# A change to a kernel

A Trainium2 kernel in raw Bass. Each change is traced through the code before it is run; then its result is given, and at the end why.

## The inputs

The reference program's inputs, by name, type and shape:

~~~text
L0_attn_u: float32 [4, 1024, 256]
L0_attn_log_neg_real: float32 [64]
L0_attn_imag: float32 [64]
L0_attn_B_mat: float32 [64, 256]
L0_attn_C_mat: float32 [256, 64]
L0_attn_D: float32 [256]
L0_attn_gamma: float32 [256]
L0_attn_beta: float32 [256]
L0_ffn_gate_w: float32 [64, 256]
L0_ffn_gate_bias: float32 [64]
L0_ffn_eg_w: float32 [64, 128, 256]
L0_ffn_eu_w: float32 [64, 128, 256]
L0_ffn_ed_w: float32 [64, 256, 128]
L0_ffn_sg_w: float32 [256, 256]
L0_ffn_su_w: float32 [256, 256]
L0_ffn_sd_w: float32 [256, 256]
L1_attn_Wq: float32 [256, 1024]
L1_attn_bq: float32 [1024]
L1_attn_Wk: float32 [256, 1024]
L1_attn_bk: float32 [1024]
L1_attn_Wv: float32 [256, 1024]
L1_attn_bv: float32 [1024]
L1_attn_Wo: float32 [1024, 256]
L1_attn_bo: float32 [256]
L1_ffn_w_gate: int32 [768, 256]
L1_ffn_w_up: int32 [768, 256]
L1_ffn_w_down: int32 [256, 768]
~~~

## The kernel

This version passes the check below. Parts that the changes do not touch are left out, as marked.

~~~python
import math
from contextlib import ExitStack
import concourse.bass as bass
from concourse import mybir
ALU = mybir.AluOpType
ACT = mybir.ActivationFunctionType
AX = mybir.AxisListType
F32 = mybir.dt.float32
BF16 = mybir.dt.bfloat16
I32 = mybir.dt.int32
P = 128
BATCH, SEQ, D = 4, 1024, 256
T = BATCH * SEQ
NT = T // P
DC = D // P
NS = 64
E, GROUPS, TOPG, TOPK = 64, 8, 4, 6
EG = E // GROUPS
INTER = 128
# ... lines 20 to 26 stand in the diff
HT = HID // P
EPS = 1e-5
LOG_SEQ = 10
TWO_PI_HI, TWO_PI_MID, TWO_PI_LO = 6.28125, 0.0019350051879882812, 3.019916050561733e-07
ROUND_MAGIC = 12582912.0
INV_TWO_PI = 0.15915494309189535
def view(ap, dims, offset=0):
    return bass.AP(tensor=ap.tensor, offset=ap.offset + offset, ap=[list(ap.ap[0])] + [list(d) for d in dims])
def wait(eng, sem, value):
    if isinstance(value, int) and value <= 0:
        return
    eng.wait_ge(sem, value)
def settle(eng, sem):
    eng.sem_inc(sem, 1)
class Chain:
    def __init__(self, eng, sem):
        self.eng, self.sem, self.n = eng, sem, 0
    def __call__(self, ins):
        self.mark(ins)
        self.join()
    def mark(self, ins):
        self.n += 1
        ins.then_inc(self.sem, 1)
    def join(self):
        self.eng.wait_ge(self.sem, self.n)
class Alloc:
    def __init__(self, nc, ctx, tag):
        self.nc, self.ctx, self.tag = nc, ctx, tag
    def sb(self, name, shape, dt=F32):
        return self.ctx.enter_context(self.nc.sbuf_tensor(f"{self.tag}_{name}", shape, dt))
    def ps(self, name, shape=(P, 512), dt=F32):
        return self.ctx.enter_context(self.nc.psum_tensor(f"{self.tag}_{name}", list(shape), dt))
    def sem(self, name):
        return self.ctx.enter_context(self.nc.semaphore(f"{self.tag}_{name}"))
def tokens(ap):
    return ap.rearrange("(n p) d -> p n d", p=P)
def make_constants(nc, a, k):
    k.ident = a.sb("ident", [P, P])
# ... lines 65 to 68 left out
    k.iota_p = a.sb("iota_p", [P, 2])
    k.minus_half = a.sb("minus_half", [P, NT])
    s = a.sem("const")
    with nc.Block() as block:
        @block.gpsimd
        def _(pool):
# ... lines 75 to 82 left out
            c.mark(nc.gpsimd.affine_select(out=k.ident[:], in_=k.ident[:], compare_op=ALU.not_equal, fill=1.0,
                                           base=0, pattern=[[-1, P]], channel_multiplier=1))
            c.mark(nc.gpsimd.affine_select(out=k.upper[:], in_=k.upper[:], compare_op=ALU.is_gt, fill=0.0,
                                           base=0, pattern=[[1, P]], channel_multiplier=-1))
            c.mark(nc.gpsimd.affine_select(out=k.tri8[:], in_=k.tri8[:], compare_op=ALU.is_gt, fill=0.0,
                                           base=0, pattern=[[1, GROUPS], [-1, GROUPS]], channel_multiplier=0))
            c.mark(nc.gpsimd.affine_select(out=k.top_half[:], in_=k.top_half[:], compare_op=ALU.is_gt, fill=0.0,
                                           base=NS, pattern=[[0, 1]], channel_multiplier=-1))
            c.mark(nc.gpsimd.iota(k.iota_p[:], [[P, 2]], base=0, channel_multiplier=1,
                                  allow_small_or_imprecise_dtypes=True))
            c.join()
QUARTER = NT // 4
EARLY_TILES = 5
def scatter_tiles(nc, k, scratch, tiles):
    for n in tiles:
        for j in range(TOPK):
            nc.gpsimd.indirect_dma_start(
                scratch["slot_x"], bass.IndirectOffsetOnAxis(ap=k.slot[:, n, j:j + 1], axis=0),
                k.xn[:, n, :], None).then_inc(k.scattered, 16)
def normalise_and_route(nc, k, io, scratch):
    with ExitStack() as ctx:
        a = Alloc(nc, ctx, "rt")
        gate_wT, gate_bias = a.sb("gate_wT", [P, DC, E]), a.sb("gate_bias", [P, E])
        stats, mv, rstd = a.sb("stats", [P, NT, 6]), a.sb("mv", [P, NT, 2]), a.sb("rstd", [P, NT])
# ... lines 107 to 111 left out
        top8 = a.sb("top8", [P, NT, 8])
        small = a.sb("small", [P, QUARTER])
        blocks_i = a.sb("blocks_i", [P, E], I32)
        blocks, ends, base = (a.sb(s, [P, E]) for s in ("blocks", "ends", "base"))
        cmpe, bexp, diag = a.sb("cmpe", [P, 2, E]), a.sb("bexp", [P, 2]), a.sb("diag", [P, 2, P])
        bank = [a.ps(f"bank{i}") for i in range(8)]
        logits = [bank[q][:].rearrange("p (n e) -> p n e", e=E) for q in range(4)]
        turn = [bank[4 + i][:, 0:D].rearrange("p (c t) -> p c t", c=DC) for i in range(4)]
        cum = logits
        all_ = [bank[4 + q][:].rearrange("p (n e) -> p n e", e=E) for q in range(4)]
        block_of = bank[4][:, 0:2 * P]
        w_in, moments, pow_done, xn_done = (a.sem(s) for s in ("w_in", "moments", "pow", "xn"))
# ... lines 124 to 131 stand in the diff
            @block.sync
            def _(sp):
                def load_x(q):
                    sp.dma_start(k.x[:, tiles(q), :], tokens(io["u"])[:, tiles(q), :]).then_inc(x_in[q], 16)
                load_x(0)
                sp.dma_start(gate_wT[:], io["gate_wT"].rearrange("(c p) e -> p c e", p=P)).then_inc(w_in, 16)
                sp.dma_start(gate_bias[:], io["gate_bias"].partition_broadcast(P)).then_inc(w_in, 16)
                for q in range(1, 4):
                    load_x(q)
                sp.wait_ge(zeroed, 1)
# ... lines 142 to 148 stand in the diff
                    sp.dma_start(k.vec[half, 0:1], io["log_neg_real"]).then_inc(k.ssm_in, 16)
                    sp.dma_start(k.vec[half, 1:2], io["imag"]).then_inc(k.ssm_in, 16)
                    sp.dma_start(k.cT[half, :], io["cT"]).then_inc(k.ssm_in, 16)
                    sp.dma_start(k.bT[:, :, half], io["bT"].rearrange("(c p) n -> p c n", p=P)).then_inc(k.ssm_in, 16)
                sp.dma_start(k.skip[:], io["D"]).then_inc(k.ssm_in, 16)
                for dst, name in ((k.gamma, "gamma"), (k.beta, "beta")):
                    sp.dma_start(dst[:], io[name].partition_broadcast(P)).then_inc(k.ssm_in, 16)
                sp.dma_start(k.sgT[:], io["sgT"].rearrange("(c p) i -> p c i", p=P)).then_inc(k.ssm_in, 16)
                sp.dma_start(k.suT[:], io["suT"].rearrange("(c p) i -> p c i", p=P)).then_inc(k.ssm_in, 16)
                sp.dma_start(k.sdT[:], io["sdT"].rearrange("(c p) h -> p c h", p=P)).then_inc(k.ssm_in, 16)
# ... lines 159 to 164 stand in the diff
                nc.gpsimd.memset(view(keep[:], [[E, QUARTER]]), 0.0).then_inc(masks, 1)
                nc.gpsimd.memset(keep_t[:, :, 0], 0.0).then_inc(masks, 1)
                c = Chain(pool, pool_step)
                for q in range(4):
                    pool.wait_ge(moments, (q + 1) * QUARTER)
                    c(nc.gpsimd.tensor_scalar(rstd[:, tiles(q)], mv[:, tiles(q), 1], EPS, None, ALU.add))
                    nc.gpsimd.tensor_tensor(rstd[:, tiles(q)], rstd[:, tiles(q)], k.minus_half[:, tiles(q)], ALU.pow
                                            ).then_inc(pow_done, 1)
                pool.wait_ge(slots_done, 1)
                pool.wait_ge(k.slots_filled, 16 * FILLS)
                scatter_tiles(nc, k, scratch, range(EARLY_TILES))
                pool.wait_ge(masks, 4)
            @block.scalar
            def _(act):
                lag = QUARTER + 2
                for n in range(NT + 3):
                    if n < NT:
                        act.wait_ge(turned, n + 1)
                        nc.scalar.copy(k.xnT[:, :, n * P:(n + 1) * P], turn[n % 4]).then_inc(evacuated, 1)
# ... lines 184 to 188 left out
            def _(pe):
                def score_tile(n):
                    pe.wait_ge(evacuated, n + 1)
                    q, i = divmod(n, QUARTER)
                    for c in range(DC):
                        ins = nc.tensor.matmul(logits[q][:, i, :], k.xnT[:, c, n * P:(n + 1) * P], gate_wT[:, c, :],
                                               start=(c == 0), stop=(c == DC - 1), skip_group_check=True)
                    ins.then_inc(logit_done, 1)
                pe.wait_ge(w_in, 32)
                for n in range(NT + 2):
                    if n < NT:
                        pe.wait_ge(xn_done, n + 1)
                        wait(pe, evacuated, n - 3)
                        for c in range(DC):
                            ins = nc.tensor.transpose(turn[n % 4][:, c, :], k.xn[:, n, c * P:(c + 1) * P], k.ident[:])
                        ins.then_inc(turned, 1)
# ... lines 205 to 214 left out
            def _(dve):
                v = nc.vector
                c = Chain(dve, dve_step)
                def measure(q):
                    dve.wait_ge(x_in[q], 16)
                    for n in range(q * QUARTER, (q + 1) * QUARTER):
                        c.mark(v.bn_stats(stats[:, n, :], k.x[:, n, :]))
                    c.join()
                    for n in range(q * QUARTER, (q + 1) * QUARTER):
                        v.bn_aggr(mv[:, n, :], stats[:, n, :]).then_inc(moments, 1)
# ... lines 225 to 231 stand in the diff
                    dve.wait_ge(score_done, q + 1)
                    c(v.tensor_tensor(sc, sc, view(gate_bias[:], [[0, QUARTER], [1, E]]), ALU.add))
                    c(v.tensor_reduce(gm[:], sc.rearrange("p n (g e) -> p n g e", g=GROUPS), AX.X, ALU.max))
                    other = view(gm[:], [[GROUPS, QUARTER], [0, GROUPS], [1, GROUPS]])
                    own = view(gm[:], [[GROUPS, QUARTER], [1, GROUPS], [0, GROUPS]])
                    a4 = view(cmpa[:], [[E, QUARTER], [GROUPS, GROUPS], [1, GROUPS]])
                    b4 = view(cmpb[:], [[E, QUARTER], [GROUPS, GROUPS], [1, GROUPS]])
                    c.mark(v.tensor_tensor(a4, other, own, ALU.is_gt))
                    c(v.tensor_tensor(b4, other, own, ALU.is_equal))
                    c(v.tensor_tensor(b4, b4, view(k.tri8[:], [[0, QUARTER], [GROUPS, GROUPS], [1, GROUPS]]), ALU.mult))
# ... lines 242 to 286 left out
                c(v.tensor_tensor_scan(ends[:], k.ones[:, 0:E], blocks[:], 0.0, ALU.mult, ALU.add))
                c(v.tensor_tensor(base[:], ends[:], blocks[:], ALU.subtract))
                c(v.tensor_scalar(base[:], base[:], float(P), 1.0, ALU.mult, ALU.add))
                c(v.tensor_tensor(excl[:], excl[:], tot[:], ALU.subtract))
                for q in range(4):
                    c.mark(v.tensor_tensor(key[:, tiles(q), :], cum[q],
                                           excl[:, :, tiles(q)].rearrange("p e n -> p n e"), ALU.add))
                c.join()
                c(v.tensor_tensor(key[:], key[:], view(base[:], [[0, NT], [1, E]]), ALU.add))
                c(v.tensor_tensor(key[:], key[:], sel[:], ALU.mult))
# ... lines 297 to 302 stand in the diff
                c.join()
                c(v.tensor_reduce(bexp[:], cmpe[:], AX.X, ALU.add))
                c(v.tensor_scalar(bexp[:], bexp[:], float(E - 1), None, ALU.min))
# ... lines 306 to 313 stand in the diff
                    c(v.tensor_tensor(gt[:], gt[:], comb[:], ALU.mult))
                    c(v.tensor_reduce(k.choice_w[:, j, :], gt[:], AX.X, ALU.add))
                dve.wait_ge(widx_done, 1)
def recurrence_and_shared(nc, k, io, scratch):
    with ExitStack() as ctx:
        a = Alloc(nc, ctx, "ssm")
        bT, cT, sgT, suT, sdT, vec, skip, gamma, beta = (
            k.bT, k.cT, k.sgT, k.suT, k.sdT, k.vec, k.skip, k.gamma, k.beta)
        diag = a.sb("diag", [P, DC, P])
# ... lines 323 to 329 left out
        stats, mv, rstd = a.sb("stats", [P, NT, 6]), a.sb("mv", [P, NT, 2]), a.sb("rstd", [P, NT])
# ... lines 331 to 335 left out
        w_in, moments, scattered = k.ssm_in, a.sem("moments"), k.scattered
        dve_step, act_step, pool_step, diag_done = a.sem("dve"), a.sem("act"), a.sem("pool"), a.sem("diag")
        e_done, ang_done, trig_done = a.sem("e"), a.sem("ang"), a.sem("trig")
        z_done, z_free, hs_done, y_done = (a.sem(s) for s in ("z_done", "z_free", "hs_done", "y_done"))
        u_done, pow_done = a.sem("u_done"), a.sem("pow")
        g_done, silu_done, sh_done, sy_done, sy_free = (
            a.sem(s) for s in ("g_done", "silu", "sh_done", "sy_done", "sy_free"))
        HALF = SEQ // 512
        with nc.Block() as block:
# ... lines 345 to 347 left out
            def _(act):
                act.wait_ge(w_in, W_ALL)
                c = Chain(act, act_step)
                c(nc.scalar.activation(sv[:, 0:1], vec[:, 0:1], ACT.Exp))
                nc.scalar.activation(sv[:, 1:2], sv[:, 0:1], ACT.Exp, scale=-1.0).then_inc(e_done, 1)
# ... lines 353 to 364 left out
                for b in range(BATCH):
                    if b < BATCH - 1:
                        silu(2 * b + 2)
                    for n in range(8 * b, 8 * b + 8):
                        act.wait_ge(y_done, n + 1)
                        nc.scalar.copy(xs[:, n, :], y[n % 2][:, 0:D]).then_inc(u_done, 1)
# ... lines 371 to 373 left out
            def _(pool):
                c = Chain(pool, pool_step)
                at = EARLY_TILES
                for g, until in enumerate(ROOT_AT):
                    scatter_tiles(nc, k, scratch, range(at, until))
                    at = until
                    pool.wait_ge(moments, (g + 1) * NT // 2)
                    part = slice(g * NT // 2, (g + 1) * NT // 2)
                    c(nc.gpsimd.tensor_scalar(rstd[:, part], mv[:, part, 1], EPS, None, ALU.add))
                    nc.gpsimd.tensor_tensor(rstd[:, part], rstd[:, part], k.minus_half[:, part], ALU.pow
                                            ).then_inc(pow_done, 1)
                scatter_tiles(nc, k, scratch, range(at, NT))
                pool.wait_ge(scattered, 16 * NT * TOPK)
            @block.vector
            def _(dve):
                v = nc.vector
                c = Chain(dve, dve_step)
                dve.wait_ge(w_in, W_ALL)
# ... lines 392 to 397 left out
                def add_shared(q):
                    for n in range(4 * q, 4 * q + 4):
                        dve.wait_ge(sy_done, n + 1)
                        v.tensor_tensor(k.x[:, n, :], k.x[:, n, :], sy[n % 2][:, 0:D], ALU.add).then_inc(sy_free, 1)
                def normalise(g):
                    part = slice(g * NT // 2, (g + 1) * NT // 2)
# ... lines 404 to 468 left out
                for b in range(BATCH):
# ... lines 470 to 474 left out
                    if b >= 2:
                        dve.wait_ge(y_done, 8 * (b - 1))
# ... lines 477 to 485 left out
                    for n in range(8 * b, 8 * b + 8):
                        v.bn_aggr(mv[:, n, :], stats[:, n, :]).then_inc(moments, 1)
# ... lines 488 to 495 left out
            def _(pe):
                pe.wait_ge(w_in, W_ALL)
                def states_in(b):
                    for h in range(HALF):
                        n = b * HALF + h
                        wait(pe, z_free, n - 1)
                        for c in range(DC):
                            ins = nc.tensor.matmul(z[h][:], bT[:, c, :], k.xnT[:, c, n * 512:(n + 1) * 512],
                                                   start=(c == 0), stop=(c == DC - 1))
                        ins.then_inc(z_done, 1)
                def outputs(b):
                    pe.wait_ge(hs_done, b + 1)
                    pe.wait_ge(diag_done, DC)
                    for j in range(8):
# ... lines 510 to 512 left out
                        for h in range(DC):
                            ins = nc.tensor.matmul(y[n % 2][:, h * P:(h + 1) * P], k.xnT[:, h, n * P:(n + 1) * P],
                                                   diag[:, h, :], start=False, stop=(h == DC - 1))
                        ins.then_inc(y_done, 1)
                def up(q):
                    for i in range(NSH):
                        n = q * NSH + i
                        wait(pe, sh_done, n)
                        for dst, w in ((ups, suT), (gps, sgT)):
                            for c in range(DC):
                                ins = nc.tensor.matmul(dst[:], w[:, c, i * P:(i + 1) * P],
                                                       k.xnT[:, c, q * 512:(q + 1) * 512],
                                                       start=(c == 0), stop=(c == DC - 1))
                        ins.then_inc(g_done, 1)
# ... lines 527 to 541 left out
                for b in range(BATCH):
                    if b < BATCH - 1:
                        up(2 * b + 2)
                        states_in(b + 1)
                    outputs(b)
                    if b < BATCH - 1:
                        down(2 * b + 2)
# ... lines 549 to 572 stand in the diff
            blocks(0)
            with eng.Fori(1, TURNS) as i:
                blocks(i)
# ... lines 576 to 593 stand in the diff
                    pe.wait_ge(w_in[j], i * 16 + 16)
                    wait(pe, hid_ready, done(i, j) - 2)
                    for s in range(2):
                        for c in range(DC):
                            ins = nc.tensor.matmul(gu[j % 2][:, s, :], w[j][:, (2 * s + c) * P:(2 * s + c + 1) * P],
                                                   xT[j][:, c, :], start=(c == 0), stop=(c == DC - 1))
                    ins.then_inc(gu_done, 1)
                def down(j, i):
                    pe.wait_ge(hid_ready, done(i, j))
                    wait(pe, y_ready, done(i, j) - 2)
                    nc.tensor.matmul(yp[j % 2][:], hid[j][:], w[j][:, 2 * D:3 * D], start=True,
                                     stop=True).then_inc(y_done, 1)
# ... lines 606 to 615 left out
            def _(act):
                def blocks(i):
                    for j in range(RING + 1):
                        if j < RING:
                            act.wait_ge(gu_done, done(i, j))
                            wait(act, hid_ready, done(i, j) - RING)
                            nc.scalar.activation(gate[j][:], gu[j % 2][:, 0, :], ACT.Silu).then_inc(gate_ready, 1)
                        if j >= 1:
                            act.wait_ge(y_done, done(i, j - 1))
                            wait(act, y_out[j - 1], i * 16)
                            nc.scalar.copy(yo[j - 1][:], yp[(j - 1) % 2][:]).then_inc(y_ready, 1)
# ... lines 627 to 638 stand in the diff
                            nc.vector.tensor_tensor(hid[j - 1][:], gate[j - 1][:], gu[(j - 1) % 2][:, 1, :],
                                                    ALU.mult).then_inc(hid_ready, 1)
# ... lines 641 to 681 stand in the diff
        with nc.Block() as block:
# ... lines 683 to 702 stand in the diff
                c = Chain(dve, dve_step)
                def weights():
                    dve.wait_ge(w_in, 160)
                    for i, w in enumerate((k.wgT, k.wuT, k.wdT)):
                        v.tensor_scalar(w[:].rearrange("p c n -> p (c n)"), stage[i][:], 1.0 / 127.0, None,
                                        ALU.mult).then_inc(dequant, 1)
# ... lines 709 to 712 left out
                    c(v.tensor_copy(parts, rest[:]))
                    c.mark(v.memset(k.keep_max[:, :, 0], -3.0e38))
                    c.mark(v.memset(k.keep_min[:, :, 0], 3.0e38))
                    for row in (0, 64, 96):
                        c.mark(v.memset(k.part_rows[row:row + 1, :], 1.0))
                    c(v.tensor_tensor(rest[:], rest[:], parts, ALU.subtract))
# ... lines 719 to 742 stand in the diff
                        c.join()
                        for i in range(n + 1 - GROUP, n + 1):
                            v.bn_aggr(mv[:, i, :], stats[:, i, :]).then_inc(moments, 1)
                    if n >= GROUP + LATE and (n - LATE) % GROUP == 0:
                        normalise((n - LATE) // GROUP - 1)
                    if n == NT // 2 - 1:
                        weights()
                normalise(NT // GROUP - 1)
# ... lines 751 to 770 stand in the diff
                for i, name in enumerate(("bq", "bk", "bv")):
                    sp.dma_start(rest[:, i * HC:(i + 1) * HC], io[name].partition_broadcast(P)).then_inc(w_in, 16)
                sp.dma_start(k.wo[:], io["Wo"].rearrange("(c p) n -> p c n", p=P)).then_inc(w_in, 16)
# ... lines 774 to 787 stand in the diff
                for j in range(RING):
                    sp.wait_ge(xT_out[j], 16 * (NT // RING + (j == RING - 1)))
HU = H // 2
BLK = 16
NB = C // BLK
FRAME, FRAME_W = (C + 3) * HU, (BLK + 4) * HU
# ... lines 794 to 814 left out
def attention_and_ffn(nc, k, io, scratch):
    with ExitStack() as ctx:
# ... lines 817 to 823 left out
        xT = [a.sb(f"xT{i}", [P, DC, P]) for i in range(2)]
        x2 = a.sb("x2", [P, D])
# ... lines 826 to 833 left out
        x2_in, y_out, padded = (a.sem(s) for s in ("x2_in", "y_out", "padded"))
        xT_in = [a.sem(f"xT_in{u}") for u in range(2)]
        work_done, k_out, q_out, v_out, up_out, scanned, max_step = (
            a.sem(s) for s in ("work_done", "k_out", "q_out", "v_out", "up_out", "scanned", "max_step"))
        kp_ready, vp_ready, mult_done, sub_done, exp_done, pv_done = (
            a.sem(s) for s in ("kp", "vp", "mult", "sub", "exp", "pv"))
        num_done, den_done, log_done, inv_ready, newton = (
            a.sem(s) for s in ("num_done", "den_done", "log_done", "inv_ready", "newton"))
        silu_done, hid_done, acc_done, y_ready, settled, zeroed = (
            a.sem(s) for s in ("silu", "hid", "acc", "y_ready", "settled", "zeroed"))
# ... lines 844 to 851 left out
        def first(t):
# ... lines 853 to 859 left out
        def part(buf, c):
# ... lines 861 to 869 left out
        with nc.Block() as block:
            @block.gpsimd
            def _(pool):
                for t in (q[0], q[1], m[0], m[1]):
                    nc.gpsimd.memset(t[:, HALF:QL], 0.0).then_inc(padded, 1)
                nc.gpsimd.memset(view(pv_all[:], [[FRAME, BLK], [1, BLK * HU]]), 0.0).then_inc(padded, 1)
# ... lines 876 to 883 left out
        with nc.Block() as block:
            @block.sync
            def _(sp):
                def load(t, u):
                    if not isinstance(t, int) or t >= 2:
                        sp.wait_ge(work_done, work_use(t - 2, "U2"))
                        settle(sp, settled)
                    sp.dma_start(xT[u][:].rearrange("p c t -> p (c t)"),
                                 scratch["xT"][bass.ds(t, 1)].rearrange("o p n -> (o p) n")).then_inc(xT_in[u], 16)
# ... lines 893 to 911 left out
            def _(pool):
                def maxima(n, h, step):
                    turned = [[1, C], [C, HU]]
# ... lines 915 to 1094 left out
            def _(pe):
# ... lines 1096 to 1104 left out
                def up(u, r, s):
                    w = (wgT, wuT)[s]
                    for h in range(2):
                        tile = 2 * r + h
                        for c in range(DC):
                            ins = nc.tensor.matmul(work[:, (2 * s + h) * P:(2 * s + h + 1) * P],
# ... lines 1111 to 1114 left out
                def sum_rows(dst, buf, c):
                    a, r0, rows, width = CHUNKS[c]
                    for x in range(a * BLK + r0, a * BLK + r0 + rows):
                        for b in range(a, NB):
                            at = s_row(x) + (b - a) * P
                            ins = nc.tensor.matmul(dst[:, b * P:(b + 1) * P], buf[:, at:at + P], k.ident[:],
# ... lines 1121 to 1133 left out
                def down(t, step):
# ... lines 1135 to 1144 left out
                    for i in (2 * step - 6, 2 * step - 5):
                        ins = nc.tensor.matmul(misc[:, 0:D], attnT[:, i, :], wo[:, i, :], start=False,
                                               stop=(i == HC // P - 1))
                    if step == 6:
                        ins.then_inc(acc_done, 1)
# ... lines 1150 to 1207 left out
def lay_out_shared(k, a):
    first = {"xnT": (DC, T), "bT": (DC, P), "cT": (D,), "sgT": (DC, NSH * P), "suT": (DC, NSH * P), "sdT": (NSH, D),
# ... lines 1210 to 1214 left out
    def carve(table):
        parts, at = [], 0
        for shape in table.values():
            part = region[:, at:at + math.prod(shape)]
            at += math.prod(shape)
            parts.append(part.rearrange("p (a b) -> p a b", a=shape[0]) if len(shape) == 2 else part)
        return parts
    k.xnT, k.bT, k.cT, k.sgT, k.suT, k.sdT, k.gamma, k.beta, k.zeros, k.bu = carve(first)
    wq, wk, wv, k.wo, k.wgT, k.wuT, k.wdT, k.keep_max, k.keep_min = carve(last)
    k.wqkv = [wq, wk, wv]
    k.bias, k.part_rows = a.sb("bias", [P, 3, HC], BF16), a.sb("part_rows", [P, P], BF16)
def build(nc, io, scratch):
    k = Shared()
    with ExitStack() as outer:
        a = Alloc(nc, outer, "k")
        make_constants(nc, a, k)
# ... lines 1231 to 1240 stand in the diff
            recurrence_and_shared(nc, k, io, scratch)
            routed_experts(nc, k, io, scratch)
            combine(nc, k, io, scratch)
        attention_and_ffn(nc, k, io, scratch)
def kernel(**inputs):
    import numpy as np
# ... lines 1247 to 1254 left out
    arrays = {
# ... lines 1256 to 1262 left out
        "sgT": g[f0 + "sg_w"].T, "suT": g[f0 + "su_w"].T, "sdT": g[f0 + "sd_w"].T,
        "WqT": by_channel(g[a1 + "Wq"]), "WkT": g[a1 + "Wk"], "WvT": by_channel(g[a1 + "Wv"]),
        "Wo": by_channel(g[a1 + "Wo"].T).T,
        "bq": by_channel(g[a1 + "bq"]), "bk": g[a1 + "bk"], "bv": by_channel(g[a1 + "bv"]),
        "bo": g[a1 + "bo"],
        "wgT": g[f1 + "w_gate"].T, "wuT": g[f1 + "w_up"].T, "wdT": g[f1 + "w_down"].T,
    }
    arrays = {n: np.ascontiguousarray(v) for n, v in arrays.items()}
    nc = bacc.Bacc("TRN2", target_bir_lowering=False, num_devices=1)
    io = {n: nc.dram_tensor(n, v.shape, mybir.dt.from_np(v.dtype), kind="ExternalInput").ap()
# ... lines 1273 to 1279 stand in the diff
    return r.results[0]["out"].reshape(BATCH, SEQ, D)
~~~

## The check

Each version is built for the chip and then run in the instruction-level simulator with its race detector on. The run must end, and the outputs must be finite and agree with the reference within bounds. A version can fail by a data race, a semaphore race, a deadlock, NaN or inf, wrong values, a read of memory that it has not written, or a refusal by the build. The simulator fills memory that was never written with NaN and refuses most reads of bytes that still belong to an earlier tile.

## Change 1, to the kernel above

~~~diff
--- before.py
+++ after.py
@@ -20,7 +20,8 @@
 NSH = 2
 SLOT_BLOCKS = T * TOPK // P + E
 SLOTS = SLOT_BLOCKS * P
-FILLS, ZERO_ROW = 16, 1024
+ROW = D + 2 * TOPK
+FILLS, ZERO_ROW = 16, 4 * ROW
 H, C = 16, 64
 HC = H * C
 HID = 768
@@ -124,8 +125,10 @@
         x_in = [a.sem(f"x_in{q}") for q in range(4)]
         turned, evacuated, logit_done, score_done, zeroed = (
             a.sem(s) for s in ("turned", "evac", "logit", "score", "zeroed"))
+        tail_base = a.sb("tail_base", [P, NT, TOPK])
         masks, sel_done, cum_done, slots_done, diag_done, bexp_done, widx_done = (
             a.sem(s) for s in ("masks", "sel", "cum", "slots", "diag", "bexp", "widx"))
+        tailed = a.sem("tailed")
         dve_step, pool_step = a.sem("dve"), a.sem("pool")
         tiles = lambda q: slice(q * QUARTER, (q + 1) * QUARTER)
         with nc.Block() as block:
@@ -142,7 +145,7 @@
                 fill = scratch["slot_x"].rearrange("(q p s) d -> q p (s d)", q=FILLS, p=P)
                 for q in range(FILLS):
                     sp.dma_start(fill[q].rearrange("p (r n) -> p r n", n=ZERO_ROW),
-                                 view(k.zeros[:], [[0, SLOTS * D // (FILLS * P * ZERO_ROW)], [1, ZERO_ROW]])
+                                 view(k.zeros[:], [[0, SLOTS * ROW // (FILLS * P * ZERO_ROW)], [1, ZERO_ROW]])
                                  ).then_inc(k.slots_filled, 16)
                 for h in range(2):
                     half = slice(h * NS, (h + 1) * NS)
@@ -159,6 +162,8 @@
             @block.gpsimd
             def _(pool):
                 nc.gpsimd.memset(k.zeros[:], 0.0).then_inc(zeroed, 1)
+                nc.gpsimd.iota(tail_base[:], [[P * TOPK, NT], [1, TOPK]], base=1 - T * TOPK, channel_multiplier=TOPK,
+                               allow_small_or_imprecise_dtypes=True).then_inc(tailed, 1)
                 nc.gpsimd.memset(keep[:], 1.0).then_inc(masks, 1)
                 nc.gpsimd.memset(keep_t[:], 1.0).then_inc(masks, 1)
                 pool.wait_ge(masks, 2)
@@ -225,7 +230,7 @@
                 def normalise(q):
                     dve.wait_ge(pow_done, q + 1)
                     for n in range(q * QUARTER, (q + 1) * QUARTER):
-                        v.tensor_scalar(k.xn[:, n, :], k.x[:, n, :], mv[:, n, 0:1], rstd[:, n:n + 1],
+                        v.tensor_scalar(k.xn[:, n, 0:D], k.x[:, n, :], mv[:, n, 0:1], rstd[:, n:n + 1],
                                         ALU.subtract, ALU.mult).then_inc(xn_done, 1)
                 def select(q):
                     sc, ms, cb = score[:, tiles(q), :], key[:, tiles(q), :], comb[:, tiles(q), :]
@@ -297,6 +302,10 @@
                 for n in range(NT):
                     c.mark(v.max(top8[:, n, :], key[:, n, :]))
                 c.join()
+                dve.wait_ge(tailed, 1)
+                c.mark(v.tensor_copy(k.xn[:, :, D:D + TOPK], top8[:, :, 0:TOPK]))
+                c.mark(v.tensor_tensor(k.xn[:, :, D + TOPK:ROW], tail_base[:], top8[:, :, 0:TOPK], ALU.subtract))
+                c.join()
                 v.tensor_scalar(k.slot[:], top8[:], -1.0, None, ALU.add).then_inc(slots_done, 1)
                 for h in range(2):
                     c.mark(v.tensor_scalar(cmpe[:, h, :], ends[:], k.iota_p[:, h:h + 1], None, ALU.is_le))
@@ -306,8 +315,7 @@
                 for h in range(2):
                     v.tensor_scalar(diag[:, h, :], k.ident[:], bexp[:, h:h + 1], None, ALU.mult).then_inc(diag_done, 1)
                 dve.wait_ge(bexp_done, 1)
-                v.tensor_scalar(k.weight_row[:], block_of, float(P),
-                                k.iota_p[:, 0:1], ALU.mult, ALU.add).then_inc(widx_done, 1)
+                v.tensor_copy(k.block_expert[:], block_of).then_inc(widx_done, 1)
                 gt = score
                 for j in range(TOPK):
                     c(v.tensor_tensor(gt[:], key[:], view(top8[:], [[8, NT], [0, E]], j), ALU.is_equal))
@@ -549,24 +557,27 @@
                         up(2 * b + 3)
                         down(2 * b + 3)
 def routed_experts(nc, k, io, scratch):
-    RING = 8
+    RING, HALF_RING = 8, 4
     TURNS = SLOT_BLOCKS // RING
     with ExitStack() as ctx:
         a = Alloc(nc, ctx, "moe")
         w = [a.sb(f"w{j}", [P, 3 * D]) for j in range(RING)]
-        xr = [a.sb(f"x{j}", [P, D]) for j in range(RING)]
+        xr = a.sb("x", [P, RING, ROW])
         xT = [a.sb(f"xT{j}", [P, DC, P]) for j in range(RING)]
         gate = [a.sb(f"gate{j}", [P, P]) for j in range(RING)]
         hid = [a.sb(f"hid{j}", [P, P]) for j in range(RING)]
         yo = [a.sb(f"yo{j}", [P, D]) for j in range(RING)]
+        own = a.sb("own", [P, 2, RING])
+        hit, found = a.sb("hit", [P, RING, TOPK]), a.sb("found", [P, 2, RING])
+        row = a.sb("row", [P, RING], I32)
         tr = [a.ps(f"tr{j}", [P, DC, P]) for j in range(2)]
         gu = [a.ps(f"gu{j}", [P, 2, P]) for j in range(2)]
         yp = [a.ps(f"yp{j}", [P, D]) for j in range(2)]
         turned, xT_ready, gu_done, gate_ready, hid_ready, y_done, y_ready = (
             a.sem(s) for s in ("turned", "xT", "gu", "gate", "hid", "y_done", "y_ready"))
+        numbered, hit_done, rows_known, hit_free = (a.sem(s) for s in ("numbered", "hit", "rows_known", "hit_free"))
         w_in, x_in, y_out = ([a.sem(f"{s}{j}") for j in range(RING)] for s in ("w_in", "x_in", "y_out"))
-        weights = io["experts"]
-        sp_settled = a.sem("sp_settled")
+        sp_settled, pool_step = a.sem("sp_settled"), a.sem("pool")
         def done(i, j):
             return i * RING + (j + 1)
         def block_loop(eng, blocks):
@@ -576,18 +587,41 @@
         with nc.Block() as block:
             @block.gpsimd
             def _(pool):
-                for b in range(SLOT_BLOCKS):
-                    wait(pool, y_done, b - RING + 1)
-                    pool.indirect_dma_start(w[b % RING][:], None, weights,
-                                            bass.IndirectOffsetOnAxis(ap=k.weight_row[:, b:b + 1], axis=0)
-                                            ).then_inc(w_in[b % RING], 16)
+                c = Chain(pool, pool_step)
+                nc.gpsimd.iota(own[:, 0, :], [[P, RING]], base=1, channel_multiplier=1,
+                               allow_small_or_imprecise_dtypes=True).then_inc(numbered, 1)
+                nc.gpsimd.iota(own[:, 1, :], [[P, RING]], base=T * TOPK, channel_multiplier=1,
+                               allow_small_or_imprecise_dtypes=True).then_inc(numbered, 1)
+                pool.wait_ge(numbered, 2)
+                for i in range(TURNS):
+                    for h in range(2):
+                        part = slice(h * HALF_RING, (h + 1) * HALF_RING)
+                        pool.wait_ge(hit_done, 2 * i + h + 1)
+                        nc.gpsimd.tensor_tensor(hit[:, part, :], hit[:, part, :], xr[:, part, D + TOPK:ROW], ALU.mult
+                                                ).then_inc(rows_known, 1)
+                        pool.wait_ge(rows_known, 2 * i + h + 1)
+                        c(nc.gpsimd.tensor_tensor(hit[:, part, 0:3], hit[:, part, 0:3], hit[:, part, 3:6], ALU.add))
+                        c.mark(nc.gpsimd.tensor_tensor(found[:, 0, part], hit[:, part, 0], hit[:, part, 1], ALU.add))
+                        c(nc.gpsimd.tensor_tensor(found[:, 1, part], hit[:, part, 2], own[:, 1, part], ALU.add))
+                        c(nc.gpsimd.tensor_tensor(found[:, 0, part], found[:, 0, part], found[:, 1, part], ALU.add))
+                        c.mark(nc.gpsimd.tensor_copy(row[:, part], found[:, 0, part]))
+                        nc.gpsimd.tensor_scalar(own[:, :, part], own[:, :, part], float(RING * P), None, ALU.add
+                                                ).then_inc(hit_free, 1)
+                        c.join()
+                        for j in range(h * HALF_RING, (h + 1) * HALF_RING):
+                            pool.wait_ge(y_ready, done(i, j))
+                            pool.indirect_dma_start(scratch["picked"],
+                                                    bass.IndirectOffsetOnAxis(ap=row[:, j:j + 1], axis=0),
+                                                    yo[j][:], None).then_inc(y_out[j], 16)
+                for j in range(RING):
+                    pool.wait_ge(y_out[j], 16 * TURNS)
             @block.tensor
             def _(pe):
                 def turn(j, i):
                     pe.wait_ge(x_in[j], i * 16 + 16)
                     wait(pe, xT_ready, done(i, j) - 2)
                     for c in range(DC):
-                        ins = nc.tensor.transpose(tr[j % 2][:, c, :], xr[j][:, c * P:(c + 1) * P], k.ident[:])
+                        ins = nc.tensor.transpose(tr[j % 2][:, c, :], xr[:, j, c * P:(c + 1) * P], k.ident[:])
                     ins.then_inc(turned, 1)
                 def up(j, i):
                     pe.wait_ge(xT_ready, done(i, j))
@@ -627,12 +661,23 @@
                 block_loop(act, blocks)
             @block.vector
             def _(dve):
+                def find(i, h):
+                    part = slice(h * HALF_RING, (h + 1) * HALF_RING)
+                    if not isinstance(i, int):
+                        dve.wait_ge(hit_free, i * 2 + (h - 1))
+                    nc.vector.tensor_tensor(hit[:, part, :], xr[:, part, D:D + TOPK],
+                                            view(own[:, 0, part], [[1, HALF_RING], [0, TOPK]]), ALU.is_equal
+                                            ).then_inc(hit_done, 1)
                 def blocks(i):
+                    if isinstance(i, int):
+                        dve.wait_ge(numbered, 2)
                     for j in range(RING + 1):
                         if j < RING:
                             dve.wait_ge(turned, done(i, j))
                             wait(dve, gu_done, done(i, j) - RING)
                             nc.vector.tensor_copy(xT[j][:], tr[j % 2][:]).then_inc(xT_ready, 1)
+                        if j and j % HALF_RING == 0:
+                            find(i, j // HALF_RING - 1)
                         if j >= 1:
                             dve.wait_ge(gate_ready, done(i, j - 1))
                             wait(dve, y_done, done(i, j - 1) - RING)
@@ -641,41 +686,40 @@
                 block_loop(dve, blocks)
             @block.sync
             def _(sp):
-                blocks_of = lambda t: scratch[t].rearrange("(b p) d -> p b d", p=P)
-                def load(i, j):
-                    wait(sp, turned, done(i, j) - RING)
-                    settle(sp, sp_settled)
-                    sp.dma_start(xr[j][:].unsqueeze(1), blocks_of("slot_x")[:, bass.ds(i * RING + j, 1), :]
-                                 ).then_inc(x_in[j], 16)
-                def store(i, j):
-                    sp.wait_ge(y_ready, done(i, j))
-                    settle(sp, sp_settled)
-                    sp.dma_start(blocks_of("slot_out")[:, bass.ds(i * RING + j, 1), :], yo[j][:].unsqueeze(1)
-                                 ).then_inc(y_out[j], 16)
-                for j in range(RING):
-                    load(0, j)
-                with sp.Fori(1, TURNS) as i:
+                x_rows = scratch["slot_x"].rearrange("(b p) d -> p b d", p=P)
+                w_rows = io["experts"].rearrange("(e p) d -> p e d", p=P)
+                def load_x(i, j):
+                    if not isinstance(i, int) or i:
+                        sp.wait_ge(turned, done(i, j) - RING)
+                        sp.wait_ge(rows_known, i * 2 + (j // HALF_RING - 1))
+                        settle(sp, sp_settled)
+                    sp.dma_start(xr[:, j:j + 1, :], x_rows[:, bass.ds(i * RING + j, 1), :]).then_inc(x_in[j], 16)
+                def load_w(i, j):
+                    wait(sp, y_done, done(i, j) - RING)
+                    expert = sp.value_load(k.block_expert[0:1, bass.ds(i * RING + j, 1)], min_val=0, max_val=E - 1)
+                    sp.dma_start(w[j][:].unsqueeze(1), w_rows[:, bass.ds(expert, 1), :]).then_inc(w_in[j], 16)
+                def turn_in(i):
                     for j in range(RING):
-                        load(i, j)
-                        store(i - 1, j)
-                for j in range(RING):
-                    store(TURNS - 1, j)
-                for j in range(RING):
-                    sp.wait_ge(y_out[j], 16 * TURNS)
+                        load_x(i, j)
+                        load_w(i, j)
+                block_loop(sp, turn_in)
 def combine(nc, k, io, scratch):
     with ExitStack() as ctx:
         a = Alloc(nc, ctx, "cmb")
-        RING, GROUP, LATE = 4, 8, 2
+        RING, GROUP, LATE, DIAG = 4, 4, 2, 5
+        AFTER = GROUP + LATE + 1
         y = [a.sb(f"y{j}", [P, TOPK, D]) for j in range(RING)]
+        diag = [a.sb(f"diag{i}", [P, DIAG, P]) for i in range(3)]
         bo = a.sb("bo", [P, D])
         stats, mv, rstd = a.sb("stats", [P, NT, 6]), a.sb("mv", [P, NT, 2]), a.sb("rstd", [P, NT])
         xT = a.sb("xT", [P, RING, DC, P])
         stage = [a.sb(f"stage{i}", [P, DC * HID], I32) for i in range(3)]
         rest = a.sb("rest", [P, 3 * HC])
         tr = [a.ps(f"tr{j}", [P, DC, P]) for j in range(2)]
-        summed, moments, pow_done, xn_done, turned, evacuated, x2_done, x2_out, bo_in, w_in, dequant = (
-            a.sem(s) for s in ("summed", "moments", "pow", "xn", "turned", "evac", "x2", "x2_out", "bo_in",
-                               "w_in", "dequant"))
+        acc = [a.ps(f"acc{j}") for j in range(2)]
+        first_done, diag_ready, acc_done, summed, moments, pow_done, xn_done, turned, evacuated = (
+            a.sem(s) for s in ("first", "diag", "acc", "summed", "moments", "pow", "xn", "turned", "evac"))
+        x2_done, x2_out, bo_in, w_in, dequant = (a.sem(s) for s in ("x2", "x2_out", "bo_in", "w_in", "dequant"))
         y_in, xT_out = ([a.sem(f"{s}{j}") for j in range(RING)] for s in ("y_in", "xT_out"))
         dve_step, pool_step = a.sem("dve"), a.sem("pool")
         members = lambda g: slice(g * GROUP, (g + 1) * GROUP)
@@ -683,20 +727,11 @@
             @block.gpsimd
             def _(pool):
                 c = Chain(pool, pool_step)
-                def root(g):
+                for g in range(NT // GROUP):
                     pool.wait_ge(moments, (g + 1) * GROUP)
                     c(nc.gpsimd.tensor_scalar(rstd[:, members(g)], mv[:, members(g), 1], EPS, None, ALU.add))
                     nc.gpsimd.tensor_tensor(rstd[:, members(g)], rstd[:, members(g)], k.minus_half[:, members(g)],
                                             ALU.pow).then_inc(pow_done, 1)
-                for n in range(NT):
-                    wait(pool, summed, n - RING + 1)
-                    for j in range(TOPK):
-                        pool.indirect_dma_start(y[n % RING][:, j, :], None, scratch["slot_out"],
-                                                bass.IndirectOffsetOnAxis(ap=k.slot[:, n, j:j + 1], axis=0)
-                                                ).then_inc(y_in[n % RING], 16)
-                    if n >= GROUP + LATE and (n - LATE) % GROUP == 0:
-                        root((n - LATE) // GROUP - 1)
-                root(NT // GROUP - 1)
             @block.vector
             def _(dve):
                 v = nc.vector
@@ -719,24 +754,27 @@
                     c(v.tensor_copy(parts[64:128, :], rest[64:128, :]))
                     c(v.tensor_tensor(rest[64:128, :], rest[64:128, :], parts[64:128, :], ALU.subtract))
                     c(v.tensor_copy(parts[96:128, :], rest[96:128, :]))
+                def last_choice(n):
+                    dve.wait_ge(y_in[n % RING], 16 * (n // RING + 1))
+                    v.scalar_tensor_tensor(out=k.x[:, n, :], in0=y[n % RING][:, DIAG, :],
+                                           scalar=k.choice_w[:, DIAG, n:n + 1], in1=k.x[:, n, :],
+                                           op0=ALU.mult, op1=ALU.add).then_inc(first_done, 1)
                 def normalise(g):
                     dve.wait_ge(pow_done, g + 1)
                     for n in range(g * GROUP, (g + 1) * GROUP):
-                        v.tensor_scalar(k.xn[:, n, :], k.x[:, n, :], mv[:, n, 0:1], rstd[:, n:n + 1],
+                        v.tensor_scalar(k.xn[:, n, 0:D], k.x[:, n, :], mv[:, n, 0:1], rstd[:, n:n + 1],
                                         ALU.subtract, ALU.mult).then_inc(xn_done, 1)
                     dve.wait_ge(xn_done, (g + 1) * GROUP)
                     dve.wait_ge(bo_in, 16)
                     v.tensor_tensor(k.x[:, members(g), :], k.x[:, members(g), :],
                                     view(bo[:], [[0, GROUP], [1, D]]), ALU.add).then_inc(x2_done, 1)
+                last_choice(0)
                 for n in range(NT):
-                    dve.wait_ge(y_in[n % RING], 16 * TOPK * (n // RING + 1))
-                    for j in range(TOPK):
-                        ins = v.scalar_tensor_tensor(out=k.x[:, n, :], in0=y[n % RING][:, j, :],
-                                                     scalar=k.choice_w[:, j, n:n + 1], in1=k.x[:, n, :],
-                                                     op0=ALU.mult, op1=ALU.add)
-                        if j < TOPK - 1:
-                            c(ins)
-                    ins.then_inc(summed, 1)
+                    if n + 1 < NT:
+                        last_choice(n + 1)
+                    dve.wait_ge(first_done, n + 1)
+                    dve.wait_ge(acc_done, n + 1)
+                    v.tensor_tensor(k.x[:, n, :], k.x[:, n, :], acc[n % 2][:, 0:D], ALU.add).then_inc(summed, 1)
                     dve.wait_ge(summed, n + 1)
                     c.mark(v.bn_stats(stats[:, n, :], k.x[:, n, :]))
                     if n % GROUP == GROUP - 1:
@@ -751,20 +789,56 @@
                 dve.wait_ge(dequant, 3)
             @block.tensor
             def _(pe):
-                for n in range(NT):
-                    pe.wait_ge(xn_done, n + 1)
-                    wait(pe, evacuated, n - 1)
-                    for c in range(DC):
-                        ins = nc.tensor.transpose(tr[n % 2][:, c, :], k.xn[:, n, c * P:(c + 1) * P], k.ident[:])
-                    ins.then_inc(turned, 1)
+                for n in range(NT + AFTER):
+                    if n < NT:
+                        pe.wait_ge(y_in[n % RING], 16 * (n // RING + 1))
+                        pe.wait_ge(diag_ready, n + 1)
+                        wait(pe, summed, n - 1)
+                        for j in range(DIAG):
+                            ins = nc.tensor.matmul(acc[n % 2][:, 0:D], diag[n % 3][:, j, :], y[n % RING][:, j, :],
+                                                   start=(j == 0), stop=(j == DIAG - 1))
+                        ins.then_inc(acc_done, 1)
+                    if n >= AFTER:
+                        i = n - AFTER
+                        pe.wait_ge(xn_done, i + 1)
+                        wait(pe, evacuated, i - 1)
+                        for c in range(DC):
+                            ins = nc.tensor.transpose(tr[i % 2][:, c, :], k.xn[:, i, c * P:(c + 1) * P], k.ident[:])
+                        ins.then_inc(turned, 1)
             @block.scalar
             def _(act):
-                for n in range(NT):
-                    act.wait_ge(turned, n + 1)
-                    wait(act, xT_out[n % RING], 16 * (n // RING))
-                    nc.scalar.copy(xT[:, n % RING], tr[n % 2][:]).then_inc(evacuated, 1)
+                def weigh(n):
+                    wait(act, acc_done, n - 2)
+                    for j in range(DIAG):
+                        ins = nc.scalar.activation(diag[n % 3][:, j, :], k.ident[:], ACT.Copy,
+                                                   scale=k.choice_w[:, j, n:n + 1])
+                    ins.then_inc(diag_ready, 1)
+                weigh(0)
+                weigh(1)
+                for n in range(2, NT + AFTER):
+                    if n < NT:
+                        weigh(n)
+                    if n >= AFTER:
+                        i = n - AFTER
+                        act.wait_ge(turned, i + 1)
+                        wait(act, xT_out[i % RING], 16 * (i // RING))
+                        nc.scalar.copy(xT[:, i % RING], tr[i % 2][:]).then_inc(evacuated, 1)
             @block.sync
             def _(sp):
+                picked = scratch["picked"][0:T * TOPK, :].rearrange("(n p j) d -> n p (j d)", p=P, j=TOPK)
+                def load(n):
+                    wait(sp, summed, n - RING + 1)
+                    sp.dma_start(y[n % RING][:].rearrange("p j d -> p (j d)"), picked[n]).then_inc(y_in[n % RING], 16)
+                def store(n):
+                    sp.wait_ge(evacuated, n + 1)
+                    sp.dma_start(scratch["xT"][n], xT[:, n % RING].rearrange("p c t -> p (c t)")
+                                 ).then_inc(xT_out[n % RING], 16)
+                    if n % GROUP == GROUP - 1:
+                        sp.wait_ge(x2_done, n // GROUP + 1)
+                        sp.dma_start(tokens(scratch["x2"])[:, members(n // GROUP), :],
+                                     k.x[:, members(n // GROUP), :]).then_inc(x2_out, 16)
+                for n in range(RING):
+                    load(n)
                 sp.dma_start(bo[:], io["bo"].partition_broadcast(P)).then_inc(bo_in, 16)
                 for i, name in enumerate(("WqT", "WkT", "WvT")):
                     sp.dma_start(k.wqkv[i][:], io[name].rearrange("(c p) n -> p c n", p=P)).then_inc(w_in, 16)
@@ -774,14 +848,11 @@
                 for i, (name, c) in enumerate((("wgT", DC), ("wuT", DC), ("wdT", HT))):
                     sp.dma_start(stage[i][:].rearrange("p (c n) -> p c n", c=c),
                                  io[name].rearrange("(c p) n -> p c n", p=P)).then_inc(w_in, 16)
-                for n in range(NT):
-                    sp.wait_ge(evacuated, n + 1)
-                    sp.dma_start(scratch["xT"][n], xT[:, n % RING].rearrange("p c t -> p (c t)")
-                                 ).then_inc(xT_out[n % RING], 16)
-                    if n % GROUP == GROUP - 1:
-                        sp.wait_ge(x2_done, n // GROUP + 1)
-                        sp.dma_start(tokens(scratch["x2"])[:, members(n // GROUP), :],
-                                     k.x[:, members(n // GROUP), :]).then_inc(x2_out, 16)
+                for n in range(RING, NT + AFTER + 1):
+                    if n < NT:
+                        load(n)
+                    if n >= AFTER + 1:
+                        store(n - AFTER - 1)
                 sp.dma_start(scratch["xT"][NT], xT[:, RING - 1].rearrange("p c t -> p (c t)")
                              ).then_inc(xT_out[RING - 1], 16)
                 sp.wait_ge(x2_out, 16 * NT // GROUP)
@@ -1231,10 +1302,10 @@
         lay_out_shared(k, a)
         with ExitStack() as early:
             b = Alloc(nc, early, "e")
-            k.x, k.xn = b.sb("x", [P, NT, D]), b.sb("xn", [P, NT, D])
+            k.x, k.xn = b.sb("x", [P, NT, D]), b.sb("xn", [P, NT, ROW])
             k.slot = b.sb("slot", [P, NT, 8], I32)
             k.choice_w = b.sb("choice_w", [P, TOPK, NT])
-            k.weight_row = b.sb("weight_row", [P, SLOT_BLOCKS], I32)
+            k.block_expert = b.sb("block_expert", [P, SLOT_BLOCKS], I32)
             k.vec, k.skip = b.sb("vec", [P, 2]), b.sb("skip", [P, DC])
             k.slots_filled, k.scattered, k.ssm_in = b.sem("slots_filled"), b.sem("scattered"), b.sem("ssm_in")
             normalise_and_route(nc, k, io, scratch)
@@ -1273,7 +1344,7 @@
           for n, v in arrays.items()}
     io["out"] = nc.dram_tensor("out", (T, D), F32, kind="ExternalOutput").ap()
     scratch = {n: nc.dram_tensor(n, shape, F32).ap() for n, shape in (
-        ("slot_x", (SLOTS, D)), ("slot_out", (SLOTS, D)), ("x2", (T, D)),
+        ("slot_x", (SLOTS, ROW)), ("picked", (T * TOPK + SLOTS, D)), ("x2", (T, D)),
         ("xT", (NT + 1, P, D)))}
     build(nc, io, scratch)
     r = run_bass_kernel_spmd(nc, [arrays], core_ids=[0])
~~~

### Trace

1. The hunks in order:
   - `ROW` = 256+12 = 268 and `ZERO_ROW` = 1072.
   - Routing gains `tail_base` and `tailed`, a fill of `slot_x` by `ROW`, an iota, `xn[..., 0:D]`, two tail writes into `k.xn`, and `k.block_expert` in place of `weight_row`.
   - Experts: `xr` becomes one tile. `own`, `hit`, `found`, `row` and the semaphores `numbered`, `hit`, `rows_known`, `hit_free` are new. Pool scatters `yo` to `picked`; SP loads x and w, w by `value_load`.
   - Combine: GROUP 4, AFTER 7, `diag` ×3, `acc` ×2. PE sums five choices, DVE adds the sixth, and SP loads `picked`.
   - Build: `k.xn` is widened, and the scratch shapes change.

2. Fill sizes. SLOT_BLOCKS = 192+64 = 256 and SLOTS = 32768. 32768·268/(16·128·1072) = 4 exactly, and one partition takes 16 rows·268 = 4288 = 4·1072. The declared size of `k.zeros` is in lines left out. Pool still fills it before `zeroed`, and `pool.wait_ge(k.slots_filled, 16 * FILLS)` precedes the scatters.

3. Tail arithmetic. `tail_base` = 1−24576+6t+j with t = 128n+p. `top8` holds slot+1, so the second tail is 6t+j−24576−slot. `own[:,0]` = slot+1 and `own[:,1]` = 24576+slot. One of the six columns hits, and hit·tail+own1 = 6t+j. In an empty slot all tails are 0, `own` ≥ 1 never hits, and the row is 24576+slot ≤ 57343, inside `picked` with 57344 rows. All numbers are exact in fp32.

4. Are the tails in `k.xn` before a scatter? `dve.wait_ge(tailed, 1)` follows the join over `max`. Both writes are marked and joined before `slots_done`, on which Pool waits. PE reads only columns 0 to 255 of `xn`. Closed.

5. `block_expert` is a PSUM-to-int32 copy of `block_of`, 256 wide, with values clamped to 63. `widx_done` is awaited in that block, and the SP reads come in a later block. The old row number was expert·128+p, so `"(e p) d -> p e d"` selects the same weights.

6. SP reuse of x.
   - At i=0 no wait is needed. At i=1, j=0 it waits `turned` ≥ 1 and `rows_known` ≥ 1; j=4 waits `rows_known` ≥ 2. At i=31, j=7 it waits 62.
   - Pool increments once per half, on the multiply that reads the second tail; DVE's read of the first tail precedes it through `hit_done`. The transposes are covered by `turned`.
   - `load_w` waits `y_done` ≥ done(i,j)−8, the down matmul that last read this w.

7. The hit buffers.
   - DVE's find(0,0) runs at j=4 after `turned` ≥ 5, so x 0 to 3 have landed. find(0,1) runs at j=8.
   - For i=1, `hit_free` ≥ 1 and then ≥ 2, matching one increment per half. Pool's reads of `hit` are joined before the `own` update that raises `hit_free`.
   - Pool's next read of `own[:,1]` is behind `hit_done`, which DVE raised after `hit_free`. `numbered` ≥ 2 covers the first use on both engines.

8. Is `row` rewritten too early? In turn i Pool copies into `row[:, part]` while the scatter of turn i−1 used it as its index.
   - No direct wait on `y_out` stands before that copy. ACT's `wait(act, y_out[j - 1], i * 16)` orders only some columns ahead of find(i,h), so data completion of columns 2 and 3 need not be known.
   - The Trainium skill's DMA page says that descriptors of a GpSimd DMA are generated on the Q7 cores. The index is thus consumed by Pool's own descriptor generation, not by the later data movement.
   - The next copy is four scatters, another half and several semaphore round trips later on that queue. The GPSIMD page warns that Pool instructions do not hold cores against each other, so this is not fully closed. If a checker assigned the index read to the transfer's completion, this would be a race.

9. Pool scatter of `yo`: it waits `y_ready` ≥ done(i,j), and ACT overwrites `yo` only after `y_out`. Every real row 6t+j is written once, and dummy rows are distinct. The final waits of 16·32 close before the block ends, so `picked` is complete for combine.

10. Does the expert loop deadlock? SP at (1,0) needs `rows_known` 1 from find(0,0), which needs only turn-0 loads. Pool (0,0) then waits y_ready 1 to 4, which turn 0 supplies. SP at (1,4) needs `rows_known` 2, from find(0,1) before the last hid. PE's own block order is left out; no printed wait goes forward a turn.

11. Combine, first trips.
    - load(0..3) are free; load(4) waits `summed` ≥ 1, so tile 0's matmuls and `last_choice` are finished.
    - ACT weigh(3) waits `acc_done` ≥ 1, freeing `diag[0]`. PE at n=2 waits `summed` ≥ 1, freeing `acc[0]`. DVE issues last_choice(n+1), then waits `first_done` and `acc_done` for n.

12. Combine, middle. DVE normalises group 0 at n=6, and PE first transposes at n=7 after acc(7). acc(7) needs load(7), issued at SP n=7, ahead of store(0) at n=8. ACT at n=7 does weigh(7) before its copy. Group g is normalised at 4g+6 and needed at 4g+7. The last cases are normalise(7) after n=31, PE i=28 at n=35 and SP store(31) at n=39. No cycle is found.

13. Operands: ACT Copy with a `[P,1]` scale is an ordinary pointer scale. `acc` takes 256 fp32 in a 2 KiB tile, two tiles, so DVE's read and PE's next write are in different banks. Off-diagonal zeros multiply finite rows. `k.xn` grows 1536 bytes, `diag` adds 7680, `xr` 384 and `tail_base` 768; the total cannot be formed because region sizes are hidden.

14. Counts: `x2_out` is 8 stores = 128 = 16·32/4, and `xT_out` is unchanged at 8 per slot plus one. `bo_in` is loaded before SP enters its waiting loop.

15. Weighing: every new exchange but one has a closing wait. The riskiest access is the rewrite of `row`, rested on Pool consuming the indices before its later copy, with `c.join()` closing the forward direction. Unseen space totals come next. A pass is forecast, with a data race on `row` as the main alternative.

Verdict before the run: it passes the check (chance of passing: 66 in 100).

### Result

The version failed with a data race.

~~~text
RaceCondition: Single-core race (core 0)
WRITE(moe_row) without proper synchronization with prior op READ(moe_row) that updates moe_y_out1 to 16, but this WRITE only waited on moe_y_out1 >= 0.
Prior Instruction I-2475 :  PL DMACopy out=[dt.float32@picked_set:[[256, 57344], [1, 256]]] in=[dt.float32@moe_yo1_set:[[256, 128], [1, 256]], dt.int32@moe_row_set+1:[[8, 128], [1, 1]], R[Pool_last_index_2473]] queue=qPoolDynamic mode=Copy oob_is_err=True cce_op=AluOpType.bypass single_packet=False ant_dge_precooked=False  update:S[moe_y_out1]+=16
Current Instruction I-2523 :  PL TensorCopy wait:S[moe_pool]>=14 out=[dt.int32@moe_row_set:[[8, 128], [1, 4]]] in=[dt.float32@moe_found_set:[[16, 128], [1, 4]]]  update:S[moe_pool]++1
~~~

## Trying a fix

Step 8 found this. Copy I-2523 rewrites `row` in turn 1 while turn 0's scatter I-2475 holds its index read until `moe_y_out1` reaches 16. Pool must wait for 16·i on all four `y_out` of the half before copying, since ACT's waits cover only some columns.

~~~diff
--- before.py
+++ after.py
@@ -605,4 +605,6 @@
                         c(nc.gpsimd.tensor_tensor(found[:, 1, part], hit[:, part, 2], own[:, 1, part], ALU.add))
                         c(nc.gpsimd.tensor_tensor(found[:, 0, part], found[:, 0, part], found[:, 1, part], ALU.add))
+                        for j in range(h * HALF_RING, (h + 1) * HALF_RING):
+                            wait(pool, y_out[j], 16 * i)
                         c.mark(nc.gpsimd.tensor_copy(row[:, part], found[:, 0, part]))
                         nc.gpsimd.tensor_scalar(own[:, :, part], own[:, :, part], float(RING * P), None, ALU.add
~~~

In turn i each `y_out[j]` has received exactly i scatters, so 16·i means that every earlier index read of the half is complete. The awaited scatters are already issued and need nothing from the current turn, so no cycle arises, and no space is added. The run stopped in the expert loop, so a fault in combine may still be hidden: `weigh` increments `diag_ready` only on its last activation. A pass is more likely than not. Chance of passing: 77 in 100.

The patched version passed the check.

The run confirms that Pool's waits on `y_out` close the race, that the build fits, and that combine holds in the simulator; the patched version was not run on a chip. The patch cures the fault. The waits on columns 0 and 4 repeat order that ACT and DVE already gave. It gives up the overlap of the copy into `row` with the half's previous scatters. No other printed index tile is rewritten.

## Why change 1 failed

The deciding rule comes from the message: to the race detector, an indirect DMA's read of its index tile lasts until that DMA's own completion increment. Before the change `weight_row` and `slot` were each written once, before any DMA read them, so nothing had to hold a rewrite back.

The Trainium skill's DMA page has Q7 cores generate the descriptors of a GpSimd DMA. That alone does not fix when the last index is read, so harm on a chip is unclear.

The trace in hindsight. Step 8 found the right pair and let it go. It wrote "The index is thus consumed by Pool's own descriptor generation, not by the later data movement", and even named the checker rule under which this is a race. From who generates the descriptors it inferred when the index read ends, and step 15 rested the pass on that inference. The `c.join()` cited there closes the forward direction, from the copy to the scatter, but it counts compute instructions and does nothing for the rewrite.

Step 8 also said "data completion of columns 2 and 3 need not be known". Column 1 belongs there. ACT issues the gate for j=2 before the copy of `yo[1]`, so `wait(act, y_out[j - 1], i * 16)` is sure to have covered only column 0 when find(1,0) runs: DVE has by then waited for the gate of j=2 and for no later one. In the second half the same count covers column 4 and leaves 5 to 7 open.

The remark "so this is not fully closed" was right, and the round trips that it counted do not wait for every scatter. The printed code showed the lack: the scatter's only increment is `.then_inc(y_out[j], 16)`, and Pool's only wait on it was `16 * TURNS`, after the loop. The deciding counts in steps 6, 7, 11 and 12 hold.

To carry over. When an indirect DMA's index tile is rewritten, find for each DMA that read the rewritten columns a wait that proves its completion, or an explicit GpSimd drain, that is ordered before the rewrite, on the rewriting engine or through another. Issue from the same Pool queue did not satisfy this checker.
